# A change to a kernel

A Trainium2 kernel in raw Bass. Each change is traced through the code before it is run; then its result is given, and at the end why.

## The inputs

From the reference program:

~~~python
kernel_name = 'mk_flamingo_gated_d2_seqx_r4_53ba38'
~~~

The reference program's inputs, by name, type and shape:

~~~text
x: float32 [8, 256, 512]
ctx_2048: float32 [8, 256, 512]
mask_Bx1x2048_fk1: float32 [8, 1, 512]
g_xattn: float32 [2]
g_ffn: float32 [2]
L0_xattn_Wq: float32 [256, 256]
L0_xattn_bq: float32 [256]
L0_xattn_Wk: float32 [256, 256]
L0_xattn_bk: float32 [256]
L0_xattn_Wv: float32 [256, 256]
L0_xattn_bv: float32 [256]
L0_ffn_gate_w: float32 [64, 512]
L0_ffn_wg: float32 [64, 512, 192]
L0_ffn_wu: float32 [64, 512, 192]
L0_ffn_wd: float32 [64, 192, 512]
L1_xattn_Wi: float32 [1536, 16]
L1_xattn_bi: float32 [16]
L1_xattn_Wf: float32 [1536, 16]
L1_xattn_bf: float32 [16]
L1_xattn_ln_scale: float32 [512]
L1_ffn_rn_pre1: float32 [512]
L1_ffn_rn_pre2: float32 [512]
L1_ffn_rn_post1: float32 [512]
L1_ffn_rn_post2: float32 [512]
L1_ffn_rn_post: float32 [512]
L1_ffn_w_gate: float32 [512, 2048]
L1_ffn_w_up: float32 [512, 2048]
L1_ffn_w_down: float32 [2048, 512]
L1_ffn_router_w: float32 [512, 8]
L1_ffn_router_scale: float32 [512]
L1_ffn_per_expert_scale: float32 [8]
L1_ffn_we_gate: float32 [8, 512, 256]
L1_ffn_we_up: float32 [8, 512, 256]
L1_ffn_we_down: float32 [8, 256, 512]
~~~

## The kernel

This version passes the check below. Parts that the changes do not touch are left out, as marked.

~~~python
import numpy as np
import concourse.bass as bass
from concourse import mybir
from contextlib import ExitStack
F32 = mybir.dt.float32
BF16 = mybir.dt.bfloat16
I32 = mybir.dt.int32
U32 = mybir.dt.uint32
ALU = mybir.AluOpType
ACT = mybir.ActivationFunctionType
AX = mybir.AxisListType
P = 128
B, C, T = 8, 256, 512
CT = C // P
NT = B * CT
NTOK = B * C
HC = T // P
NH = 16
class Chain:
    def __init__(self, eng, sem, base=0):
        self.eng, self.sem, self.base, self.n = eng, sem, base, 0
    def __call__(self, ins):
        self.n += 1
        ins.then_inc(self.sem, 1)
        self.eng.wait_ge(self.sem, self.base + self.n)
class Room:
    def __init__(self, nc, ctx, tag):
        self.nc, self.ctx, self.tag, self.sems = nc, ctx, tag, []
        ctx.callback(self.clear)
# ... lines 30 to 33 left out
    def sb(self, name, shape, dt=F32):
        return self.ctx.enter_context(self.nc.sbuf_tensor(f"{self.tag}_{name}", shape, dt))
    def ps(self, name, shape, dt=F32):
        return self.ctx.enter_context(self.nc.psum_tensor(f"{self.tag}_{name}", shape, dt))
    def sem(self, name):
        self.sems.append(self.nc.alloc_semaphore(f"{self.tag}_{name}"))
        return self.sems[-1]
    def block(self):
        return self.ctx.enter_context(self.nc.Block())
# ... lines 43 to 62 stand in the diff
            pool.wait_ge(filled, 1)
            nc.gpsimd.affine_select(out=K["ident"][:], in_=K["ident"][:], compare_op=ALU.not_equal, fill=1.0,
                                    base=0, pattern=[[-1, P]], channel_multiplier=1).then_inc(filled, 1)
        @block.scalar
        def _(act):
            act.wait_ge(gload, 32)
# ... lines 69 to 74 stand in the diff
def row_stats(nc, K, tag, eps, mean, rstd, second=None):
    with ExitStack() as ctx:
        r = Room(nc, ctx, tag)
        ag = r.sb("ag", [P, NT, 2])
        v = r.sb("v", [P, NT])
        dv = r.sem("dv")
        root = r.sem("root")
        ready = r.sem("ready")
        block = r.block()
        @block.vector
        def _(dve):
            c = Chain(dve, dv)
            for i in range(NT):
                ins = nc.vector.bn_aggr(ag[:, i, :], K["bn"][:, i, :])
            c(ins)
# ... lines 90 to 94 left out
            c(nc.vector.tensor_copy(mean[:], ag[:, :, 0]))
            dve.wait_ge(root, 1)
            c(nc.vector.reciprocal(rstd[:], v[:]))
        @block.scalar
        def _(act):
            act.wait_ge(ready, 1)
            nc.scalar.activation(v[:], v[:], ACT.Sqrt).then_inc(root, 1)
HD = 16
GH = 4
NG = NH // GH
NN = B * NG
QROWS = ("h", "h", "m", "h", "l", "m")
KROWS = ("h", "m", "h", "l", "h", "m")
NEG = 1000000.0
MROW = 6 * HD
# ... lines 110 to 121 stand in the diff
    with ExitStack() as outer:
        o = Room(nc, outer, "at")
        mean = o.sb("mean", [P, NT])
# ... lines 125 to 333 stand in the diff
        r = Room(nc, ctx, "sm")
        Q = r.sb("Q", [P, RING, GH, T], BF16)
        Kk = r.sb("K", [P, RING, GH, T], BF16)
        negm = r.sb("negm", [P, 2, GH * HC])
        mrow = r.sb("mrow", [GH * HC, 2, P])
        mrest = r.sb("mrest", [GH * HC, P])
        mparts = r.sb("mparts", [GH * HC, 2, 3, P], BF16)
        Pe = r.sb("P", [P, 4, 2, T])
        Vg = r.sb("Vg", [P, 2, HC, GH, 32])
        O = r.sb("O", [P, 4, T])
        rden = r.sb("rden", [P, T])
        tmb = r.sb("tmb", [P, 2, T])
# ... lines 346 to 352 left out
        made = r.sem("made")
        stacked = [r.sem(f"stacked{u}") for u in range(RING)]
# ... lines 355 to 374 left out
        apart = r.sem("apart")
        block = r.block()
# ... lines 377 to 387 left out
        def _(pool):
            nc.gpsimd.memset(dsel[:], 0.0).then_inc(made, 1)
            nc.gpsimd.memset(sel[:], 0.0).then_inc(made, 1)
            nc.gpsimd.memset(Vg[:], 0.0).then_inc(made, 1)
            pool.wait_ge(made, 3)
            for q in range(2):
                v = dsel[:, q, 64 * q:64 * q + 64].rearrange("p (j d) -> p j d", j=GH)
                nc.gpsimd.affine_select(out=v, in_=v, compare_op=ALU.not_equal, fill=1.0, base=-HD,
                                        pattern=[[-32, GH], [0, HD]], channel_multiplier=1).then_inc(made, 1)
                v = sel[:, q, 64 * q:64 * q + 64].rearrange("p (j d) -> p j d", j=GH)
                nc.gpsimd.affine_select(out=v, in_=v, compare_op=ALU.not_equal, fill=1.0, base=0,
                                        pattern=[[-32, GH], [-1, HD]], channel_multiplier=1).then_inc(made, 1)
            pool.wait_ge(made, 7)
            def step(j, g, u):
                q = j - 1
                if within(q, 0, NN):
# ... lines 404 to 406 left out
                    m, mp = mrow[:, w % 2, :], [mparts[:, w % 2, k, :] for k in range(3)]
                    pool.sem_inc(apart, 1)
                    c(nc.gpsimd.tensor_copy(mp[0], m))
                    c(nc.gpsimd.tensor_tensor(mrest[:], m, mp[0], ALU.subtract))
                    pool.sem_inc(apart, 1)
# ... lines 412 to 417 left out
                    pool.sem_inc(apart, 1)
# ... lines 419 to 421 left out
                    pool.sem_inc(apart, 1)
                    pool.dma_start(Q[MAXROW:NROW, w, :, :].rearrange("p h t -> p (h t)"),
                                   S["mx"][w].rearrange("j k p -> j (k p)")).then_inc(m_rows[w], 16)
                    if within(q, 2, NN):
                        pool.wait_ge(valued, 4 * q - 4)
                    pool.sem_inc(apart, 1)
                    nc.gpsimd.tensor_copy(Vg[:, w % 2, :, :, 0:VW],
                                          V[:, bass.ds(q, 1), :].rearrange("p a (s h w) -> p (a s) h w", s=HC, h=GH))\
                      .then_inc(v_ready, 1)
                if u % 2 == 1 and within(j, 5, NN + 4):
                    i, b = 2 * g + u // 2 - 2, (u // 2) % 2
                    pool.wait_ge(num_read, i + 1)
                    pool.wait_ge(tm_loaded[b], 16 * g)
                    nc.gpsimd.tensor_tensor(res[:, b, :], res[:, b, :], tmb[:, b, :], ALU.mult).then_inc(masked, 1)
                    pool.wait_ge(masked, i + 1)
                    x = X[:, bass.ds(i, 1), :].rearrange("p a t -> p (a t)")
                    nc.gpsimd.tensor_tensor(x, x, res[:, b, :], ALU.add).then_inc(finished, 1)
            steps(pool, step)
# ... lines 440 to 466 stand in the diff
                for u in range(RING):
                    step(RING * g + u, g, u)
            for j in range(NN - RING, NN + 4):
                step(j, j // RING, j % RING)
        STACK = 16 * (12 + 2)
        @block.tensor
        def _(pe):
            pe.wait_ge(made, 7)
            def maxima(n, g, u, half):
                for k in (2 * half, 2 * half + 1):
                    h, t = k // HC, k % HC
                    if k == 0:
                        pe.wait_ge(stacked[u], STACK * g + STACK)
                    if not isinstance(n, int) or n > 0 or k >= 2:
                        pe.wait_ge(m_read, GH * HC * n + k - 1)
# ... lines 482 to 494 left out
            def step(j, g, u):
                n, w = j - 2, (u - 2) % RING
                i = 2 * g + u // 2 - 2
                for half in range(8):
# ... lines 499 to 501 left out
                    if within(n, 0, NN):
                        if half == 0:
                            pe.wait_ge(m_rows[w], 16 * (g + (u - 2) // RING) + 16)
                        if not isinstance(n, int) or n > 0 or half >= 2:
                            pe.wait_ge(exped, 8 * n + half - 1)
# ... lines 507 to 511 left out
                    if half == 1 and within(j - 1, 0, NN):
                        pe.wait_ge(m_read, GH * HC * j)
# ... lines 514 to 519 left out
                        nc.tensor.transpose(ps_x[0:GH * HC, 0:P], negm[:, (u - 1) % 2, :], ident[:]).then_inc(m_turned, 1)
# ... lines 521 to 600 left out
def route(nc, io, X, K, S, tag, E, TOP, logit_w, mean, rstd, table, slots, dense=None, scale=None, owner=None):
    ident = K["ident"]
    per_tile = owner is None
    with ExitStack() as ctx:
        r = Room(nc, ctx, tag)
        wraw = r.sb("wraw", [P, HC, E])
# ... lines 607 to 609 left out
        xn = r.sb("xn", [P, T])
# ... lines 611 to 633 left out
        first = r.sb("first", [P, slots, 2], I32)
# ... lines 635 to 643 left out
        made = r.sem("made")
        loaded = r.sem("loaded")
# ... lines 646 to 648 left out
        normed = r.sem("normed")
        stored = r.sem("stored")
# ... lines 651 to 663 left out
        dv = r.sem("dv")
        apart = r.sem("apart")
        block = r.block()
# ... lines 667 to 757 left out
        def _(act):
            with act.Fori(0, NT) as i:
                act.wait_ge(turned, i + 1)
                nc.scalar.activation(xnT[:], ps_t[:], ACT.Copy).then_inc(xT_ready, 1)
                act.wait_ge(top_ready, i + 1)
                nc.scalar.activation(e8[:], m8[:, 0:TOP], ACT.Exp, bias=nm[:, 0:1]).then_inc(e_ready, 1)
# ... lines 764 to 867 left out
PER_TILE_STEPS = {True: 20, False: 18}
def experts(nc, io, S, tag, I, blocks, table, wg, wu, wd, func, pre, owner=None):
    IC = I // 2
    RING = 4
# ... lines 872 to 887 left out
        ident = r.sb("id", [P, P])
# ... lines 889 to 892 left out
        made = r.sem("made")
# ... lines 894 to 908 left out
        apart = r.sem("apart")
        block = r.block()
# ... lines 911 to 1072 left out
def moe0(nc, io, X, K, S):
    gate = K["gate"]
    E = io["m0_gate_w"].shape[0]
    with ExitStack() as outer:
        o = Room(nc, outer, "m0")
        mean = o.sb("mean", [P, NT])
        rstd = o.sb("rstd", [P, NT])
# ... lines 1080 to 1086 left out
        loaded = [r.sem(f"loaded{k}") for k in range(8)]
        summed = r.sem("summed")
        added = r.sem("added")
        block = r.block()
        @block.sync
        def _(sp):
            for i in range(2 * NT):
                if i >= 8:
                    sp.wait_ge(added, i // 2 - 3)
                sp.dma_start(y[:, i % 8, :], S[f"y{i % 2}"][i // 2 * P:i // 2 * P + P]).then_inc(loaded[i % 8], 16)
        @block.gpsimd
        def _(pool):
            for i in range(NT):
                a, b = 2 * i % 8, 2 * i % 8 + 1
                for k in (a, b):
                    pool.wait_ge(loaded[k], 16 * (2 * i // 8) + 16)
                nc.gpsimd.tensor_tensor(y[:, a, :], y[:, a, :], y[:, b, :], ALU.add).then_inc(summed, 1)
        @block.vector
        def _(dve):
            for i in range(NT + 1):
                if i < NT:
                    dve.wait_ge(summed, i + 1)
                    nc.vector.scalar_tensor_tensor(out=X[:, i, :], in0=y[:, 2 * i % 8, :], scalar=gate[:, 2:3],
                                                   in1=X[:, i, :], op0=ALU.mult, op1=ALU.add).then_inc(added, 1)
                if i > 0:
                    dve.wait_ge(added, i)
                    nc.vector.bn_stats(K["bn"][:, i - 1, :], X[:, i - 1, :])
DH = T // NH
# ... lines 1115 to 1118 left out
LN_EPS = 1e-6
# ... lines 1120 to 1122 left out
        mean = o.sb("mean", [P, NT])
        rstd = o.sb("rstd", [P, NT])
# ... lines 1125 to 1130 left out
    ident = K["ident"]
# ... lines 1132 to 1136 left out
        wraw = r.sb("wraw", [P, 2, HC, G2])
        brow = r.sb("brow", [P, G2])
        ones = r.sb("ones", [P, C])
        xn = r.sb("xn", [P, 2, T])
# ... lines 1141 to 1156 left out
        made = r.sem("made")
        wload = r.sem("wload")
        summed = r.sem("summed")
        c_in = [r.sem(f"c_in{u}") for u in range(4)]
        normed = r.sem("normed")
# ... lines 1162 to 1165 left out
        kept = [r.sem(f"kept{u}") for u in range(4)]
# ... lines 1167 to 1176 left out
        dv = r.sem("dv")
        block = r.block()
# ... lines 1179 to 1193 left out
        def _(pool):
            nc.gpsimd.memset(ones[:], 1.0).then_inc(made, 1)
# ... lines 1196 to 1205 left out
            def load(i, g, u):
                if not isinstance(i, int) or i >= 4:
                    sp.wait_ge(c_turned, i - 3)
                sp.dma_start(cx[:, u, :], ctx_t[i]).then_inc(c_in[u], 16)
# ... lines 1210 to 1276 left out
            def norm(i, g, u):
                if not isinstance(i, int) or i >= 2:
                    dve.wait_ge(q_turned, i - 1)
                nc.vector.tensor_scalar(xn[:, u % 2, :], X[:, bass.ds(i, 1), :].rearrange("p a t -> p (a t)"),
                                        mean[:, bass.ds(i, 1)], rstd[:, bass.ds(i, 1)],
                                        ALU.subtract, ALU.mult).then_inc(normed, 1)
# ... lines 1283 to 1313 left out
def mix(nc, io, X, K, S, acol, en):
    gate = K["gate"]
    with ExitStack() as ctx:
# ... lines 1317 to 1324 left out
        Cm = r.sb("C", [P, 4, SW])
# ... lines 1326 to 1333 left out
        made = r.sem("made")
# ... lines 1335 to 1348 left out
        apart = r.sem("apart")
        block = r.block()
        def batches(eng, batch):
            for n in range(2):
                batch(n, 0, n)
            with eng.Fori(1, B // 2 - 1) as g:
                for u in range(2):
                    batch(2 * g + u, g, u)
            for n in range(B - 2, B):
                batch(n, n // 2, n % 2)
        def past(n, k):
            return not isinstance(n, int) or n >= k
# ... lines 1361 to 1425 left out
            def batch(n, g, u):
                for pair in range(NH // 2):
                    if pair + 1 < NH // 2:
                        scores(n, g, u, pair + 1)
                    elif not (isinstance(n, int) and n == B - 1):
                        scores(n + 1, g + u, 1 - u, 0)
                    values(n, g, u, pair)
# ... lines 1433 to 1436 left out
            def batch(n, g, u):
                act.wait_ge(masked, n + 1)
                for h in range(NH):
                    if past(n, 1) or h >= 8:
                        act.wait_ge(c_ready, NH * n + h - 7)
                    bh = NH * n + h
                    nc.scalar.activation(D[:, h % 8, 0:C], D0[:, u, h, 0:C], ACT.Exp, bias=acol[:, 0, 0, bass.ds(bh, 1)])
                    nc.scalar.activation(D[:, h % 8, C:SW], D0[:, u, h, C:SW], ACT.Exp,
                                         bias=acol[:, 0, 1, bass.ds(bh, 1)]).then_inc(d_ready, 1)
                    if h == ROOT_AT and past(n, 1):
                        act.wait_ge(var_ready, n)
                        nc.scalar.activation(rs[:], st[:], ACT.Sqrt).then_inc(root, 1)
# ... lines 1449 to 1452 left out
        def _(dve):
# ... lines 1454 to 1458 left out
            def finish(n, g, u, k):
# ... lines 1460 to 1487 left out
                elif k == 9:
                    ins = nc.vector.tensor_reduce(st[:], sq[:], AX.X, ALU.add)
                elif k == 10:
                    ins = nc.vector.tensor_scalar(st[:], st[:], 1.0 / DH, LN_EPS, ALU.mult, ALU.add)
                elif k == 11:
                    dve.sem_inc(var_ready, 1)
                    ins = nc.vector.tensor_tensor(h2, h2, lnb[:].unsqueeze(1).broadcast_to([P, CT, T]), ALU.mult)
                elif k == 12:
                    dve.wait_ge(root, n + 1)
                    ins = nc.vector.reciprocal(rs[:], rs[:])
                elif k == 13:
                    ins = nc.vector.tensor_tensor(hv[:], hv[:], rs[:].unsqueeze(2).broadcast_to(wide), ALU.mult)
                elif k == 14:
                    ins = nc.vector.scalar_tensor_tensor(out=x, in0=h2, scalar=gate[:, 1:2], in1=x,
                                                         op0=ALU.mult, op1=ALU.add)
                else:
                    t = bass.ds(CT * n + k - 15, 1)
                    ins = nc.vector.bn_stats(K["bn"][:, t, :].rearrange("p a s -> p (a s)"),
                                             X[:, t, :].rearrange("p a t -> p (a t)"))
                ins.then_inc(df, 1)
            def batch(n, g, u):
# ... lines 1509 to 1532 left out
def dense_ffn(nc, io, S, dT):
    I = io["f1_w_gate"].shape[1]
# ... lines 1535 to 1537 left out
    with ExitStack() as ctx:
# ... lines 1539 to 1554 left out
        stored = [r.sem("stored_a"), r.sem("stored_d")]
        credit = r.sem("credit")
        block = r.block()
# ... lines 1558 to 1607 left out
        def _(act):
            with act.Fori(0, NG4) as q:
                for ic in range(IC):
                    act.wait_ge(up, IC * q + ic + 1)
                    nc.scalar.activation(g[:, ic % 2, :], ps_g[:, ic % 2, :], ACT.Gelu_apprx_tanh).then_inc(acted, 1)
                act.wait_ge(down, IC * q + IC)
                for t in (0, 2):
                    act.wait_ge(stored[0], 32 * q + 8 * t + 16)
                    nc.scalar.activation(out[:, 0, :], ps_o[:, t, :], ACT.Copy).then_inc(copied[0], 1)
        @block.vector
        def _(dve):
            dve.sem_inc(credit, 2)
            with dve.Fori(0, NG4) as q:
                for ic in range(IC):
                    dve.wait_ge(acted, IC * q + ic + 1)
                    dve.wait_ge(credit, IC * q + ic + 1)
                    nc.vector.tensor_tensor(h[:, ic % 2, :], g[:, ic % 2, :], ps_u[:, ic % 2, :], ALU.mult)\
                      .then_inc(h_ready, 1)
                dve.wait_ge(down, IC * q + IC)
                for t in (1, 3):
                    dve.wait_ge(stored[1], 32 * q + 8 * (t - 1) + 16)
                    nc.vector.tensor_copy(out[:, 1, :], ps_o[:, t, :]).then_inc(copied[1], 1)
        @block.gpsimd
        def _(pool):
            with pool.Fori(0, NG4) as q:
                for ic in range(IC):
                    pool.wait_ge(down, IC * q + ic + 1)
                    pool.sem_inc(credit, 1)
def ffn1(nc, io, X, K, S, out):
    gate = K["gate"]
    E = io["f1_router_w"].shape[1]
    with ExitStack() as outer:
        o = Room(nc, outer, "f1")
        dT = o.sb("dT", [P, HC, NTOK])
        with ExitStack() as inner:
            o2 = Room(nc, inner, "f1s")
            mean = o2.sb("mean", [P, NT])
            rstd = o2.sb("rstd", [P, NT])
# ... lines 1646 to 1651 left out
    with ExitStack() as outer:
# ... lines 1653 to 1673 left out
        stored = r.sem("stored")
        dv = r.sem("dv")
        block = r.block()
        @block.sync
        def _(sp):
            for i in range(NT):
# ... lines 1680 to 1682 left out
                for k, (dst, src) in enumerate(((m[:, i, :], S["y0"]), (m1[:, i % 4, :], S["y1"]))):
                    sp.dma_start(dst, src[i * P:i * P + P]).then_inc(m_in[i % 4], 16)
                sp.dma_start(d[:, i, :], S["dn"][i]).then_inc(d_in[i % 4], 16)
            for k, w in enumerate(("f1_rn_post1", "f1_rn_post2", "f1_rn_post")):
                sp.dma_start(post[:, k, :], row_of(io[w])).then_inc(post_in, 16)
            for i in range(NT):
                sp.wait_ge(finished, i + 1)
                sp.dma_start(out[i], X[:, i, :]).then_inc(stored, 16)
            sp.wait_ge(stored, 16 * NT)
        @block.gpsimd
        def _(pool):
            for i in range(NT):
                pool.wait_ge(m_in[i % 4], 32 * (i // 4) + 32)
                nc.gpsimd.tensor_tensor(m[:, i, :], m[:, i, :], m1[:, i % 4, :], ALU.add).then_inc(m_summed, 1)
            for i in range(NT):
                pool.wait_ge(scaled, 2 * i + 2)
                nc.gpsimd.tensor_tensor(d[:, i, :], d[:, i, :], m[:, i, :], ALU.add).then_inc(summed, 1)
            for i in range(NT):
                pool.wait_ge(last_scaled, i + 1)
                nc.gpsimd.tensor_tensor(X[:, i, :], X[:, i, :], d[:, i, :], ALU.add).then_inc(finished, 1)
        @block.scalar
        def _(act):
            n = 0
            def square(src, total):
# ... lines 1707 to 1709 left out
                nc.scalar.activation(junk[:], src, ACT.Square, accum_out=total).then_inc(squared, 1)
# ... lines 1711 to 1724 left out
        def _(dve):
# ... lines 1726 to 1732 left out
            for i in range(NT):
                for k, v in enumerate((d, m)):
# ... lines 1735 to 1742 left out
            for i in range(NT):
                nc.vector.scalar_tensor_tensor(out=d[:, i, :], in0=d[:, i, :], scalar=rt2[:, i:i + 1],
                                               in1=post[:, 2, :], op0=ALU.mult, op1=ALU.mult).then_inc(last_scaled, 1)
RMS_EPS = 1e-6
BLOCKS1 = (2 * NTOK - 8) // P + 8
def scratch(nc):
# ... lines 1749 to 1760 stand in the diff
    dram("table0", [P, 64, 2], I32)
    dram("nm", [B * NH, C])
    dram("qT", [B, P, HC, C])
    dram("cT", [B, P, HC, C])
    dram("table1", [P, BLOCKS1, 2], I32)
    dram("owner", [1, BLOCKS1], I32)
    dram("dn", [NT, P, T])
    return d
def program(nc, io, out):
    with ExitStack() as ctx:
        X = ctx.enter_context(nc.sbuf_tensor("residual", [P, NT, T], F32))
        K = {"ident": ctx.enter_context(nc.sbuf_tensor("ident", [P, P], F32)),
             "gate": ctx.enter_context(nc.sbuf_tensor("gate", [P, 4], F32)),
# ... lines 1774 to 1780 stand in the diff
        ffn1(nc, io, X, K, S, out.rearrange("b (c p) t -> (b c) p t", p=P))
_NAMES = {
    "x": "x", "ctx": "ctx_2048", "mask": "mask_Bx1x2048_fk1", "g_xattn": "g_xattn", "g_ffn": "g_ffn",
    "Wq": "L0_xattn_Wq", "bq": "L0_xattn_bq", "Wk": "L0_xattn_Wk", "bk": "L0_xattn_bk", "Wv": "L0_xattn_Wv",
    "bv": "L0_xattn_bv", "m0_gate_w": "L0_ffn_gate_w", "m0_wg": "L0_ffn_wg", "m0_wu": "L0_ffn_wu",
# ... lines 1786 to 1799 left out
    arrays, io = {}, {}
# ... lines 1801 to 1803 left out
        io[short] = nc.dram_tensor(f"in_{name}", a.shape, _mybir.dt.from_np(a.dtype), kind="ExternalInput").ap()
# ... lines 1805 to 1808 left out
~~~

## The check

Each version is built for the chip and then run in the instruction-level simulator with its race detector on. The run must end, and the outputs must be finite and agree with the reference within bounds. A version can fail by a data race, a semaphore race, a deadlock, NaN or inf, wrong values, a read of memory that it has not written, or a refusal by the build. The simulator fills memory that was never written with NaN and refuses most reads of bytes that still belong to an earlier tile.

## Change 1, to the kernel above

~~~diff
--- before.py
+++ after.py
@@ -43,20 +43,42 @@
 def row_of(vector):
     n = vector.shape[0]
     return vector.rearrange("(a n) -> a n", a=1).broadcast_to([P, n])
-def start(nc, x_dram, X, K):
+def start(nc, x_dram, mask, X, K, S):
     with ExitStack() as ctx:
         r = Room(nc, ctx, "in")
         graw = r.sb("graw", [P, 4])
         loaded = [r.sem(f"loaded{i}") for i in range(NT)]
         filled = r.sem("filled")
         gload = r.sem("gload")
+        m = r.sb("m", [B, T])
+        a = r.sb("a", [B, T])
+        rest = r.sb("rest", [B, T])
+        mp = r.sb("mp", [B, 3, T], BF16)
+        ap = r.sb("ap", [B, 3, T], BF16)
+        one = r.sb("one", [B, 3, T], BF16)
+        mload = r.sem("mload")
+        dv = r.sem("dv")
+        split = r.sem("split")
+        stored = r.sem("stored")
         block = r.block()
         @block.sync
         def _(sp):
+            sp.dma_start(m[:], mask).then_inc(mload, 16)
             sp.dma_start(graw[:, 0:2], row_of(K["g_xattn"])).then_inc(gload, 16)
             sp.dma_start(graw[:, 2:4], row_of(K["g_ffn"])).then_inc(gload, 16)
             for i in range(NT):
                 sp.dma_start(X[:, i, :], x_dram[i]).then_inc(loaded[i], 16)
+            sp.wait_ge(split, 1)
+            n = 0
+            part = {"h": 0, "m": 1, "l": 2}
+            for rows, dst, src in ((QROWS, S["mq"], ap), (KROWS, S["mk"], mp)):
+                for k, w in enumerate(rows):
+                    sp.dma_start(dst[:, k, :], src[:, part[w], :]).then_inc(stored, 16)
+                tail = one if dst is S["mq"] else ap
+                sp.dma_start(dst[:, 6:9, :], tail[:]).then_inc(stored, 16)
+                n += len(rows) + 1
+            sp.dma_start(S["mk"][:, 9:12, :], one[:]).then_inc(stored, 16)
+            sp.wait_ge(stored, 16 * (n + 1))
         @block.gpsimd
         def _(pool):
             nc.gpsimd.memset(K["ident"][:], 0.0).then_inc(filled, 1)
@@ -69,6 +91,13 @@
             nc.scalar.activation(K["gate"][:], graw[:], ACT.Tanh)
         @block.vector
         def _(dve):
+            c = Chain(dve, dv)
+            nc.vector.memset(one[:], 1.0)
+            dve.wait_ge(mload, 16)
+            c(nc.vector.tensor_scalar(a[:], m[:], -1.0, NEG, ALU.add, ALU.mult))
+            split3(nc.vector, c, [mp[:, j, :] for j in range(3)], rest[:], m[:])
+            split3(nc.vector, c, [ap[:, j, :] for j in range(3)], rest[:], a[:])
+            dve.sem_inc(split, 1)
             for i in range(NT):
                 dve.wait_ge(loaded[i], 16)
                 nc.vector.bn_stats(K["bn"][:, i, :], X[:, i, :])
@@ -110,12 +139,11 @@
 MAXROW = MROW + 9
 NROW = MAXROW + 3
 VW = HD + 1
-def split3(dve, nc, chain, parts, rest, src):
-    chain(nc.vector.tensor_copy(parts[0], src))
-    chain(nc.vector.tensor_tensor(rest, src, parts[0], ALU.subtract))
-    chain(nc.vector.tensor_copy(parts[1], rest))
-    chain(nc.vector.tensor_tensor(rest, rest, parts[1], ALU.subtract))
-    chain(nc.vector.tensor_copy(parts[2], rest))
+def split3(engine, chain, parts, rest, src):
+    chain(engine.tensor_copy(parts[0], src))
+    chain(engine.tensor_tensor(rest, src, parts[0], ALU.subtract))
+    chain(engine.tensor_copy(parts[1], rest))
+    chain(engine.tensor_tensor(parts[2], rest, parts[1], ALU.subtract))
 def attention(nc, io, X, K, S):
     ident, gate = K["ident"], K["gate"]
     mask8 = io["mask"].rearrange("b a t -> (b a) t")
@@ -125,209 +153,219 @@
         rstd = o.sb("rstd", [P, NT])
         V = o.sb("V", [P, NN, HC * GH * VW])
         row_stats(nc, K, "at_st", 1e-5, mean, rstd)
-        with ExitStack() as ctx:
-            r = Room(nc, ctx, "mk")
-            m = r.sb("m", [B, T])
-            a = r.sb("a", [B, T])
-            rest = r.sb("rest", [B, T])
-            mp = r.sb("mp", [B, 3, T], BF16)
-            ap = r.sb("ap", [B, 3, T], BF16)
-            one = r.sb("one", [B, 3, T], BF16)
-            loaded = r.sem("loaded")
-            dv = r.sem("dv")
-            split = r.sem("split")
-            stored = r.sem("stored")
-            block = r.block()
-            @block.vector
-            def _(dve):
-                c = Chain(dve, dv)
-                c(nc.vector.memset(one[:], 1.0))
-                dve.wait_ge(loaded, 16)
-                c(nc.vector.tensor_scalar(a[:], m[:], -1.0, NEG, ALU.add, ALU.mult))
-                split3(dve, nc, c, [mp[:, j, :] for j in range(3)], rest[:], m[:])
-                split3(dve, nc, c, [ap[:, j, :] for j in range(3)], rest[:], a[:])
-                dve.sem_inc(split, 1)
-            @block.sync
-            def _(sp):
-                sp.dma_start(m[:], mask8).then_inc(loaded, 16)
-                sp.wait_ge(split, 1)
-                n = 0
-                part = {"h": 0, "m": 1, "l": 2}
-                for rows, dst, src in ((QROWS, S["mq"], ap), (KROWS, S["mk"], mp)):
-                    view = dst.rearrange("(b g) r t -> b g r t", g=NG)
-                    for g in range(NG):
-                        for k, w in enumerate(rows):
-                            sp.dma_start(view[:, g, k, :], src[:, part[w], :]).then_inc(stored, 16)
-                            n += 1
-                        tail = one if dst is S["mq"] else ap
-                        sp.dma_start(view[:, g, 6:9, :], tail[:]).then_inc(stored, 16)
-                        n += 1
-                        if dst is S["mk"]:
-                            sp.dma_start(view[:, g, 9:12, :], one[:]).then_inc(stored, 16)
-                            n += 1
-                view = S["mrep"].rearrange("(b c) t -> b c t", c=CT)
+        project(nc, io, X, K, S, mean, rstd, V)
+        attend(nc, io, X, K, S, V)
+def project(nc, io, X, K, S, mean, rstd, V):
+    ident = K["ident"]
+    mask8 = io["mask"].rearrange("b a t -> (b a) t")
+    with ExitStack() as ctx:
+        r = Room(nc, ctx, "pj")
+        wraw = r.sb("wraw", [P, 3, CT, C])
+        wT = r.sb("wT", [P, 3, CT, C])
+        bcol = r.sb("bcol", [P, 2, CT])
+        bvb = r.sb("bvb", [P, C])
+        smc = r.sb("smc", [P, B * HC])
+        tmb = r.sb("tmb", [P, 2, T])
+        src = r.sb("src", [P, 2, CT, T])
+        xn = r.sb("xn", [P, 2, CT, T])
+        full = r.sb("full", [P, CT, 2, T])
+        rest = r.sb("rest", [P, 2, T])
+        parts = r.sb("parts", [P, CT, 2, 3, T], BF16)
+        vt = r.sb("vt", [P, 4, C])
+        pt = r.ps("pt", [P, 2, 512])
+        pq = r.ps("pq", [P, 2, 512])
+        pv = r.ps("pv", [P, 4, 512])
+        wload = r.sem("wload")
+        bload = r.sem("bload")
+        transposed = r.sem("transposed")
+        evacuated = r.sem("evacuated")
+        in_loaded = [r.sem(f"in_loaded{u}") for u in range(2)]
+        normed = r.sem("normed")
+        projected = r.sem("projected")
+        proj_read = r.sem("proj_read")
+        vproj = r.sem("vproj")
+        vread = r.sem("vread")
+        v_done = r.sem("v_done")
+        made = r.sem("made")
+        dv = r.sem("dv")
+        pv_steps = r.sem("pv_steps")
+        full_ready = [r.sem("full_q"), r.sem("full_k")]
+        q_split = r.sem("q_split")
+        k_split = r.sem("k_split")
+        kept = [r.sem("kept_q"), r.sem("kept_k")]
+        apart = r.sem("apart")
+        block = r.block()
+        ctx_v = io["ctx"].rearrange("b (c p) t -> b p c t", p=P)
+        def past(b, k):
+            return not isinstance(b, int) or b >= k
+        def batches(eng, batch):
+            for b in range(2):
+                batch(b, 0, b)
+            with eng.Fori(1, B // 2) as g:
+                for u in range(2):
+                    batch(2 * g + u, g, u)
+        @block.sync
+        def _(sp):
+            for k, w in enumerate(("Wq", "Wk", "Wv")):
+                sp.dma_start(wraw[:, k, :, :], io[w].rearrange("(c p) n -> p c n", p=P)).then_inc(wload, 16)
+            def load(b, g, u):
+                if past(b, 2):
+                    sp.wait_ge(proj_read, 4 * b - 4)
+                    sp.wait_ge(vproj, HC * b - HC)
+                sp.dma_start(src[:, u, :, :], ctx_v[b]).then_inc(in_loaded[u], 16)
+                sp.dma_start(tmb[:, u, :], mask8[bass.ds(b, 1)].broadcast_to([P, T])).then_inc(in_loaded[u], 16)
+                if isinstance(b, int) and b == 0:
+                    for k, w in enumerate(("bq", "bk")):
+                        sp.dma_start(bcol[:, k, :], io[w].rearrange("(c p) -> p c", p=P),
+                                     allow_slow_non_contiguous=True).then_inc(bload, 16)
+                    sp.dma_start(bvb[:], row_of(io["bv"])).then_inc(bload, 16)
+                    sp.dma_start(smc[:], io["mask"].rearrange("b a (c p) -> p (b a c)", p=P),
+                                 allow_slow_non_contiguous=True).then_inc(bload, 16)
+            batches(sp, load)
+        @block.scalar
+        def _(act):
+            with act.Fori(0, B) as b:
                 for ct in range(CT):
-                    sp.dma_start(view[:, ct, :], m[:]).then_inc(stored, 16)
+                    for k, name, done in ((0, "qs", q_split), (1, "ks", k_split)):
+                        act.wait_ge(done, CT * b + ct + 1)
+                        act.dma_start(S[name][CT * b + ct].rearrange("j p t -> p j t"), parts[:, ct, k, :, :])\
+                           .then_inc(kept[k], 16)
+            for k in range(2):
+                act.wait_ge(kept[k], 16 * CT * B)
+        @block.tensor
+        def _(pe):
+            pe.wait_ge(wload, 16 * 3)
+            n = 0
+            for k in range(3):
+                for co in range(CT):
+                    if n >= 2:
+                        pe.wait_ge(evacuated, n - 1)
+                    for ci in range(CT):
+                        last = nc.tensor.transpose(pt[:, n % 2, ci * P:ci * P + P],
+                                                   wraw[:, k, co, ci * P:ci * P + P], ident[:])
+                    last.then_inc(transposed, 1)
                     n += 1
-                sp.wait_ge(stored, 16 * n)
-        with ExitStack() as ctx:
-            r = Room(nc, ctx, "pj")
-            wraw = r.sb("wraw", [P, 3, CT, C])
-            wT = r.sb("wT", [P, 3, CT, C])
-            bcol = r.sb("bcol", [P, 2, CT])
-            bvb = r.sb("bvb", [P, C])
-            smc = r.sb("smc", [P, B, HC])
-            tmb = r.sb("tmb", [P, 2, T])
-            src = r.sb("src", [P, 2, CT, T])
-            xn = r.sb("xn", [P, 2, CT, T])
-            full = r.sb("full", [P, 2, T])
-            rest = r.sb("rest", [P, 2, T])
-            parts = r.sb("parts", [P, 2, 2, 3, T], BF16)
-            vt = r.sb("vt", [P, 2, C])
-            pt = r.ps("pt", [P, 2, 512])
-            pq = r.ps("pq", [P, 2, 512])
-            pv = r.ps("pv", [P, 2, 512])
-            wload = r.sem("wload")
-            transposed = r.sem("transposed")
-            evacuated = r.sem("evacuated")
-            in_loaded = [r.sem(f"in_loaded{u}") for u in range(2)]
-            in_free = [r.sem(f"in_free{u}") for u in range(2)]
-            src_free = [r.sem(f"src_free{u}") for u in range(2)]
-            normed = r.sem("normed")
-            projected = r.sem("projected")
-            proj_free = r.sem("proj_free")
-            vproj = r.sem("vproj")
-            vfree = r.sem("vfree")
-            vpart = r.sem("vpart")
-            dv = r.sem("dv")
-            split_done = [r.sem(f"split_done{u}") for u in range(2)]
-            split_stored = [r.sem(f"split_stored{u}") for u in range(2)]
-            block = r.block()
-            ctx_v = io["ctx"].rearrange("b (c p) t -> b p c t", p=P)
-            @block.sync
-            def _(sp):
-                for k, w in enumerate(("Wq", "Wk", "Wv")):
-                    sp.dma_start(wraw[:, k, :, :], io[w].rearrange("(c p) n -> p c n", p=P)).then_inc(wload, 16)
-                for k, w in enumerate(("bq", "bk")):
-                    for c in range(CT):
-                        sp.dma_start(bcol[:, k, c:c + 1], io[w].rearrange("(c p a) -> c p a", p=P, a=1)[c])\
-                          .then_inc(wload, 16)
-                sp.dma_start(bvb[:], row_of(io["bv"])).then_inc(wload, 16)
-                for b in range(B):
-                    for c in range(HC):
-                        sp.dma_start(smc[:, b, c:c + 1],
-                                     io["mask"][b, 0].rearrange("(c p a) -> c p a", p=P, a=1)[c]).then_inc(wload, 16)
-                with sp.Fori(0, B // 2) as i:
-                    for u in range(2):
-                        b = 2 * i + u
-                        sp.wait_ge(in_free[u], i + 1)
-                        sp.wait_ge(src_free[u], i + 1)
-                        sp.dma_start(src[:, u, :, :], ctx_v[b]).then_inc(in_loaded[u], 16)
-                        sp.dma_start(tmb[:, u, :], mask8[bass.ds(b, 1)].broadcast_to([P, T])).then_inc(in_loaded[u], 16)
-            @block.gpsimd
-            def _(pool):
+            pe.wait_ge(evacuated, n)
+            def batch(b, g, u):
+                pe.wait_ge(in_loaded[u], 32 * g + 32)
+                pe.wait_ge(normed, b + 1)
+                for ct in range(CT):
+                    for k, rhs in enumerate((xn, src)):
+                        j = 2 * ct + k
+                        if past(b, 1) or j >= 2:
+                            pe.wait_ge(proj_read, 4 * b + j - 1)
+                        for c in range(CT):
+                            last = nc.tensor.matmul(pq[:, k, :], wT[:, k, c, ct * P:ct * P + P],
+                                                    rhs[:, u, c, :], start=(c == 0), stop=(c == CT - 1))
+                        last.then_inc(projected, 1)
+                    for s in (2 * ct, 2 * ct + 1):
+                        if past(b, 1):
+                            pe.wait_ge(vread, HC * b + s - 3)
+                        for c in range(CT):
+                            last = nc.tensor.matmul(pv[:, s, 0:C], src[:, u, c, s * P:s * P + P],
+                                                    wT[:, 2, c, :], start=(c == 0), stop=(c == CT - 1))
+                        last.then_inc(vproj, 1)
+            batches(pe, batch)
+        @block.gpsimd
+        def _(pool):
+            nc.gpsimd.memset(V[:], 1.0).then_inc(made, 1)
+            def batch(b, g, u):
+                for ct in range(CT):
+                    c = Chain(pool, pv_steps, 4 * (CT * b + ct))
+                    pool.wait_ge(full_ready[1], CT * b + ct + 1)
+                    if past(b, 1):
+                        pool.wait_ge(kept[1], 16 * (CT * (b - 1) + ct + 1))
+                    p = [parts[:, ct, 1, j, :] for j in range(3)]
+                    pool.sem_inc(apart, 1)
+                    c(nc.gpsimd.tensor_copy(p[0], full[:, ct, 1, :]))
+                    c(nc.gpsimd.tensor_tensor(rest[:, 1, :], full[:, ct, 1, :], p[0], ALU.subtract))
+                    pool.sem_inc(apart, 1)
+                    c(nc.gpsimd.tensor_copy(p[1], rest[:, 1, :]))
+                    c(nc.gpsimd.tensor_tensor(p[2], rest[:, 1, :], p[1], ALU.subtract))
+                    pool.sem_inc(k_split, 1)
+            batches(pool, batch)
+        @block.vector
+        def _(dve):
+            n = 0
+            for k in range(3):
+                for co in range(CT):
+                    dve.wait_ge(transposed, n + 1)
+                    nc.vector.tensor_scalar(wT[:, k, :, co * P:co * P + P],
+                                            pt[:, n % 2, 0:CT * P].rearrange("p (c n) -> p c n", c=CT),
+                                            HD ** -0.5 if k == 0 else 1.0, None, ALU.mult).then_inc(evacuated, 1)
+                    n += 1
+            dve.wait_ge(bload, 16 * 4)
+            first = Chain(dve, dv)
+            first(nc.vector.tensor_scalar(bcol[:, 0, :], bcol[:, 0, :], HD ** -0.5, None, ALU.mult))
+            dve.wait_ge(made, 1)
+            def norm(b, g, u):
+                if past(b, 2):
+                    dve.wait_ge(proj_read, 4 * b - 4)
+                for ct in range(CT):
+                    ins = nc.vector.tensor_scalar(xn[:, u, ct, :],
+                                                  X[:, bass.ds(CT * b + ct, 1), :].rearrange("p a t -> p (a t)"),
+                                                  mean[:, bass.ds(CT * b + ct, 1)], rstd[:, bass.ds(CT * b + ct, 1)],
+                                                  ALU.subtract, ALU.mult)
+                ins.then_inc(normed, 1)
+            def batch(b, g, u):
+                if isinstance(b, int) and b == 0:
+                    norm(0, 0, 0)
+                dve.wait_ge(in_loaded[u], 32 * g + 32)
+                for ct in range(CT):
+                    for k in range(2):
+                        j = 2 * ct + k
+                        dve.wait_ge(projected, 4 * b + j + 1)
+                        if past(b, 1):
+                            dve.wait_ge((q_split, k_split)[k], CT * (b - 1) + ct + 1)
+                        nc.vector.scalar_tensor_tensor(out=full[:, ct, k, :], in0=pq[:, k, :],
+                                                       scalar=bcol[:, k, ct:ct + 1], in1=tmb[:, u, :],
+                                                       op0=ALU.add, op1=ALU.mult).then_inc(proj_read, 1)
+                        dve.wait_ge(proj_read, 4 * b + j + 1)
+                        dve.sem_inc(full_ready[k], 1)
+                    if past(b, 1):
+                        dve.wait_ge(kept[0], 16 * (CT * (b - 1) + ct + 1))
+                    f, p = full[:, ct, 0, :], [parts[:, ct, 0, j, :] for j in range(3)]
+                    q = Chain(dve, dv, 1 + 4 * (CT * b + ct))
+                    a, z = 2 * ct, 2 * ct + 1
+                    def add_bias(s):
+                        dve.wait_ge(vproj, HC * b + s + 1)
+                        nc.vector.tensor_tensor(vt[:, s, :], pv[:, s, 0:C], bvb[:], ALU.add).then_inc(vread, 1)
+                    def times_mask(s):
+                        dve.wait_ge(vread, HC * b + s + 1)
+                        dst = V[:, bass.ds(NG * b, NG), s * GH * VW:(s + 1) * GH * VW]\
+                            .rearrange("p g (h w) -> p g h w", h=GH)[:, :, :, 0:HD]
+                        nc.vector.tensor_scalar(dst, vt[:, s, :].rearrange("p (g h w) -> p g h w", g=NG, h=GH),
+                                                smc[:, bass.ds(HC * b + s, 1)], None, ALU.mult).then_inc(v_done, 1)
+                    def start(ins):
+                        ins.then_inc(dv, 1)
+                        q.n += 1
+                    def ended():
+                        dve.wait_ge(dv, q.base + q.n)
+                    start(nc.vector.tensor_copy(p[0], f))
+                    add_bias(a)
+                    ended()
+                    start(nc.vector.tensor_tensor(rest[:, 0, :], f, p[0], ALU.subtract))
+                    add_bias(z)
+                    ended()
+                    start(nc.vector.tensor_copy(p[1], rest[:, 0, :]))
+                    times_mask(a)
+                    ended()
+                    start(nc.vector.tensor_tensor(p[2], rest[:, 0, :], p[1], ALU.subtract))
+                    times_mask(z)
+                    ended()
+                    dve.sem_inc(q_split, 1)
+                    if ct == 0 and not (isinstance(b, int) and b == B - 1):
+                        norm(b + 1, g + u, 1 - u)
+            for b in range(2):
+                batch(b, 0, b)
+            with dve.Fori(1, B // 2 - 1) as g:
                 for u in range(2):
-                    pool.sem_inc(in_free[u], 1)
-                    pool.sem_inc(src_free[u], 1)
-                    pool.sem_inc(split_stored[u], 16)
-                pool.sem_inc(proj_free, 2)
-                pool.sem_inc(vfree, 2)
-            qs_v = [S[k].rearrange("n j d h t -> n h d j t") for k in ("qs", "ks")]
-            @block.scalar
-            def _(act):
-                with act.Fori(0, B) as b:
-                    for ct in range(CT):
-                        act.wait_ge(split_done[ct], b + 1)
-                        for k in range(2):
-                            for hh in range(8):
-                                n = 4 * b + (ct * 8 + hh) // GH
-                                act.dma_start(qs_v[k][n, hh % GH], parts[HD * hh:HD * hh + HD, ct, k, :, :])\
-                                   .then_inc(split_stored[ct], 16)
-                for ct in range(CT):
-                    act.wait_ge(split_stored[ct], 256 * B + 16)
-            @block.tensor
-            def _(pe):
-                pe.wait_ge(wload, 16 * (3 + 4 + 1 + B * HC))
-                n = 0
-                for k in range(3):
-                    for co in range(CT):
-                        if n >= 2:
-                            pe.wait_ge(evacuated, n - 1)
-                        for ci in range(CT):
-                            last = nc.tensor.transpose(pt[:, n % 2, ci * P:ci * P + P],
-                                                       wraw[:, k, co, ci * P:ci * P + P], ident[:])
-                        last.then_inc(transposed, 1)
-                        n += 1
-                pe.wait_ge(evacuated, n)
-                with pe.Fori(0, B // 2) as i:
-                    for u in range(2):
-                        b = 2 * i + u
-                        pe.wait_ge(in_loaded[u], 32 * i + 32)
-                        pe.wait_ge(normed, b + 1)
-                        for ct in range(CT):
-                            for k, rhs in enumerate((xn, src)):
-                                pe.wait_ge(proj_free, 4 * b + 2 * ct + k + 1)
-                                for c in range(CT):
-                                    last = nc.tensor.matmul(pq[:, k, :], wT[:, k, c, ct * P:ct * P + P],
-                                                            rhs[:, u, c, :], start=(c == 0), stop=(c == CT - 1))
-                                last.then_inc(projected, 1)
-                        for s in range(HC):
-                            pe.wait_ge(vfree, 4 * b + s + 1)
-                            for c in range(CT):
-                                last = nc.tensor.matmul(pv[:, s % 2, 0:C], src[:, u, c, s * P:s * P + P],
-                                                        wT[:, 2, c, :], start=(c == 0), stop=(c == CT - 1))
-                            last.then_inc(vproj, 1)
-                        pe.wait_ge(vfree, 4 * b + HC + 2)
-                        pe.sem_inc(src_free[u], 1)
-            @block.vector
-            def _(dve):
-                n = 0
-                for k in range(3):
-                    for co in range(CT):
-                        dve.wait_ge(transposed, n + 1)
-                        nc.vector.tensor_copy(wT[:, k, :, co * P:co * P + P],
-                                              pt[:, n % 2, 0:CT * P].rearrange("p (c n) -> p c n", c=CT))\
-                          .then_inc(evacuated, 1)
-                        n += 1
-                per = CT + CT * 2 * (2 + 5) + HC * 2
-                first = Chain(dve, dv)
-                first(nc.vector.memset(V[:], 1.0))
-                with dve.Fori(0, B // 2) as i:
-                    c = Chain(dve, dv, 1 + i * (2 * per))
-                    for u in range(2):
-                        b = 2 * i + u
-                        for ct in range(CT):
-                            tile = CT * b + ct
-                            c(nc.vector.tensor_scalar(xn[:, u, ct, :], X[:, tile, :],
-                                                      mean[:, bass.ds(tile, 1)], rstd[:, bass.ds(tile, 1)],
-                                                      ALU.subtract, ALU.mult))
-                        dve.sem_inc(normed, 1)
-                        dve.wait_ge(in_loaded[u], 32 * i + 32)
-                        for ct in range(CT):
-                            dve.wait_ge(split_stored[ct], 256 * b + 16)
-                            for k in range(2):
-                                dve.wait_ge(projected, 4 * b + 2 * ct + k + 1)
-                                c(nc.vector.tensor_scalar(full[:, k, :], pq[:, k, :], bcol[:, k, ct:ct + 1],
-                                                          HD ** -0.5 if k == 0 else 1.0, ALU.add, ALU.mult))
-                                dve.sem_inc(proj_free, 1)
-                                c(nc.vector.tensor_tensor(full[:, k, :], full[:, k, :], tmb[:, u, :], ALU.mult))
-                                split3(dve, nc, c, [parts[:, ct, k, j, :] for j in range(3)],
-                                       rest[:, k, :], full[:, k, :])
-                            dve.sem_inc(split_done[ct], 1)
-                        dve.sem_inc(in_free[u], 1)
-                        for s in range(HC):
-                            dve.wait_ge(vproj, 4 * b + s + 1)
-                            c(nc.vector.tensor_tensor(vt[:, s % 2, :], pv[:, s % 2, 0:C], bvb[:], ALU.add))
-                            dve.sem_inc(vfree, 1)
-                            dst = V[:, bass.ds(4 * b, NG), s * GH * VW:(s + 1) * GH * VW]\
-                                .rearrange("p g (h w) -> p g h w", h=GH)[:, :, :, 0:HD]
-                            c(nc.vector.tensor_scalar(
-                                dst, vt[:, s % 2, :].rearrange("p (g h w) -> p g h w", g=NG, h=GH),
-                                smc[:, bass.ds(b, 1), s:s + 1].rearrange("p a b -> p (a b)"), None, ALU.mult))
-                    assert c.n == 2 * per
-        attend(nc, io, X, K, S, V)
+                    batch(2 * g + u, g, u)
+            for b in range(B - 2, B):
+                batch(b, b // 2, b % 2)
 def attend(nc, io, X, K, S, V):
     ident, gate = K["ident"], K["gate"]
+    mask8 = io["mask"].rearrange("b a t -> (b a) t")
     RING = 4
     NI = NN // 2
     with ExitStack() as ctx:
@@ -440,27 +478,30 @@
             pool.wait_ge(finished, NI)
         @block.sync
         def _(sp):
-            def load(q, w):
+            def load(q, w, tile, b):
+                half = slice(w % 2 * GH * HD, (w % 2 + 1) * GH * HD)
                 for k in range(6):
                     for dst, name, rows in ((Q, "qs", QROWS), (Kk, "ks", KROWS)):
                         part = {"h": 0, "m": 1, "l": 2}[rows[k]]
-                        sp.dma_start(dst[HD * k:HD * k + HD, w, :, :], S[name][q, part]).then_inc(stacked[w], 16)
+                        sp.dma_start(dst[HD * k:HD * k + HD, w, :, :],
+                                     S[name][tile, part, half, :].rearrange("(h d) t -> d h t", d=HD))\
+                          .then_inc(stacked[w], 16)
                 for dst, name, rows in ((Q, "mq", 9), (Kk, "mk", 12)):
                     sp.dma_start(dst[MROW:MROW + rows, w, :, :],
-                                 S[name][q].unsqueeze(1).broadcast_to([rows, GH, T])).then_inc(stacked[w], 16)
+                                 S[name][b].unsqueeze(1).broadcast_to([rows, GH, T])).then_inc(stacked[w], 16)
             for q in range(RING):
-                load(q, q)
+                load(q, q, q // 2, 0)
             def step(j, g, u):
                 if u % 2 == 0 and within(j, 4, NN + 4):
                     i, b = 2 * g + u // 2 - 2, (u // 2) % 2
                     if within(i, 2, NI):
                         sp.wait_ge(finished, i - 1)
-                    sp.dma_start(tmb[:, b, :], S["mrep"][bass.ds(i, 1)].broadcast_to([P, T]))\
+                    sp.dma_start(tmb[:, b, :], mask8[bass.ds(g - 1, 1)].broadcast_to([P, T]))\
                       .then_inc(tm_loaded[b], 16)
                 q = j + 2
                 if within(q, RING, NN):
                     sp.wait_ge(scored, 8 * q - 24)
-                    load(q, (u + 2) % RING)
+                    load(q, (u + 2) % RING, 2 * g + u // 2 + 1, g + (u + 2) // RING)
             for j in range(2 * RING):
                 step(j, j // RING, j % RING)
             with sp.Fori(2, NN // RING - 1) as g:
@@ -1749,12 +1790,11 @@
     d = {}
     def dram(name, shape, dt=F32):
         d[name] = nc.dram_tensor(f"scr_{name}", shape, dt, kind="Internal").ap()
-    dram("qs", [NN, 3, HD, GH, T], BF16)
-    dram("ks", [NN, 3, HD, GH, T], BF16)
-    dram("mq", [NN, 9, T], BF16)
-    dram("mk", [NN, 12, T], BF16)
+    dram("qs", [NT, 3, P, T], BF16)
+    dram("ks", [NT, 3, P, T], BF16)
+    dram("mq", [B, 9, T], BF16)
+    dram("mk", [B, 12, T], BF16)
     dram("mx", [4, 3, GH * HC, P], BF16)
-    dram("mrep", [NT, T])
     dram("xg", [NTOK + P, T])
     dram("y0", [NTOK + P, T])
     dram("y1", [NTOK + P, T])
@@ -1774,7 +1814,7 @@
              "bn": ctx.enter_context(nc.sbuf_tensor("bn", [P, NT, 6], F32)),
              "g_xattn": io["g_xattn"], "g_ffn": io["g_ffn"]}
         S = scratch(nc)
-        start(nc, io["x"].rearrange("b (c p) t -> (b c) p t", p=P), X, K)
+        start(nc, io["x"].rearrange("b (c p) t -> (b c) p t", p=P), io["mask"].rearrange("b a t -> (b a) t"), X, K, S)
         attention(nc, io, X, K, S)
         moe0(nc, io, X, K, S)
         mlstm(nc, io, X, K, S)
~~~

### Trace

1. The diff, in order.
- `start` gains mask work: buffers `m, a, rest, mp, ap, one`; semaphores `mload, dv, split, stored`; stores into `S["mq"]` and `S["mk"]`.
- `split3` loses an argument and writes `parts[2]` directly by a subtract.
- The projection becomes `project`: `full` is per `ct`, `pv` has four banks, the K split moves to gpsimd, and stores are counted by `kept[0]` and `kept[1]`.
- `attend` loads from `[tile, part, half, :]` and takes `tmb` from `mask8`.
- `scratch` reshapes `qs, ks, mq, mk` and drops `mrep`.

2. `start` counts. Each pass of the loop issues 6 + 1 stores, so n = 14. One more goes to `[:, 9:12, :]`, and the wait is 16 * 15 for 15 DMAs, which agrees. Is `one` complete before it is stored? The memset has no increment, but later DVE instructions in the same strict FIFO are waited through `dv` before `dve.sem_inc(split, 1)`. The nine `split`-chain instructions each wait on the one before. `dst[:, k, :]` is [8, 512] against `src[:, part[w], :]` of [8, 512]. All of it lands before the block ends, by `sp.wait_ge(stored, 16 * (n + 1))`.

3. `split3`: the last subtract takes fp32 and bf16 from SBUF and writes bf16 to SBUF, and its value equals the old subtract plus copy. Legal.

4. PSUM in `project`: `pt` takes 2 banks, `pq` 2, `pv` 4, in all 8 of 8. The new SBUF buffers come to about 70 KB per partition, beside X and V of about 34 KB each. There is room.

5. Loads. `load(2)` waits for `proj_read >= 4` and `vproj >= 4`, which is all of batch 0; `load(7)` waits for 24, batches 0 to 5. `in_loaded[u]` receives 32 per visit and is read at `32 * g + 32`; b = 7 gives 128, the fourth visit. Slots have separate semaphores, and a reload comes only after the slot's previous load was waited for. `bload` is 4 DMAs, waited for as 64. `smc` groups b (step 512) and c (step 128), which merge into column 4b + c, the column `HC * b + s` reads.

6. TensorE. Projection 4b + j uses bank k. The previous user is 4b + j - 2, and the wait is `4 * b + j - 1`: for b = 0, j = 2 that is 1; for b = 7, j = 3 it is 30. Both are right. `pv` bank s waits for `vread >= 4b + s - 3`, that is, use s of the batch before. Evacuation of `pt` waits for n - 1. `xn[u]` is rewritten by `norm(b + 1)` after `proj_read >= 4b`, so batch b - 1 has been read.

7. DVE counts. `first` gives dv = 1, then each (b, ct) adds four through `start`; base 1 + 4(2b + ct) agrees. On gpsimd, four chained steps with base 4(2b + ct) agree. `full[:, ct, 1]` is overwritten only after `k_split >= 2(b - 1) + ct + 1`, which follows the pool's last read. `V` is touched after `made`, and `vt` is reused a batch later, after DVE's own waits on `dv` and `proj_read` for its later instructions. The scale moves to `wT` and to `bcol[:, 0]`, so (scaled product + scaled bias) * mask equals the old value. `tensor_scalar` on `wT` reads one PSUM input, and the new `scalar_tensor_tensor` one PSUM and one SBUF tensor: legal.

8. Deadlock? ACT waits q(0,0), k(0,0), q(0,1), k(0,1). DVE in batch b needs `kept` and `k_split` of batch b - 1 only; the pool needs `kept[1]` of batch b - 1 only. No engine waits for a later step of itself.

9. `kept`. ACT issues `act.dma_start(S[name][CT * b + ct]..., parts[:, ct, k, :, :]).then_inc(kept[k], 16)`. One semaphore serves both `ct` slots. Can two of its DMAs be in flight at once? For k = 1: store (0,0) goes after `k_split >= 1`, store (0,1) after `q_split >= 2` and `k_split >= 2`. Neither q(0,1) nor k(0,1) requires that store (0,0) has completed, because `past(0, 1)` is false and no `kept` wait runs in batch 0. ACT itself waits on `kept` only at the very end. So both can be outstanding.

10. The consumer: pool at b = 1, ct = 0 executes `pool.wait_ge(kept[1], 16 * (CT * (b - 1) + ct + 1))`, that is 16, then rewrites `parts[:, 0, 1, 0, :]`. The intended 16 comes from store (0,0). The Trainium skill's DMA page says the 16 are separate increments by independent engines, that completion is not FIFO per issuing engine, and that two DMAs in flight on one semaphore can pass such a wait early; it asks for one semaphore per in-flight slot. So 16 can be made up of, say, 12 from store (0,0) and 4 from store (0,1), with the first still reading `parts`.

11. Does anything else close it? `full_ready[1] >= 3` comes from DVE, which at (1, ct = 0) waits for `k_split >= 1` and `projected`: compute only. DVE has the same form: `dve.wait_ge(kept[0], 16 * (CT * (b - 1) + ct + 1))`, before `tensor_copy(p[0], f)`. A middle trip, b = 4, ct = 1: the wait is for 128, with stores (3,1) and (4,0) possibly both out. The same ambiguity recurs in each batch after the first. The removed code had `split_stored[ct]`, one per slot, refilled only after it was waited for; that separation is gone. The final `16 * CT * B` = 256 is a full total and sound.

12. `attend`. q = j + 2 with j = 4g + u: tile (j + 2) // 2 = 2g + u // 2 + 1, batch g + (u + 2) // 4, half by w % 2 = q % 2. For q = 4: j = 2, g = 0, u = 2 gives tile 2, batch 1. For q = 31: j = 29, g = 7, u = 1 gives tile 15, batch 7. `tmb` for u = 0 has i = 2g - 2 and for u = 2 has i = 2g - 1, both of batch g - 1. `"(h d) t -> d h t"` restores the old layout, and every reader of the dropped `mrep` shown has been moved.

13. Weighing: arithmetic, space, banks and indices close. What does not close is the shared `kept[k]`, whose intermediate waits can be met by increments of two outstanding stores; the first is at b = 1. The overwrite of `parts` would be the memory side of the same fault, but the ambiguous wait is met first. The doubt left is whether the detector treats stores of one queue as ordered. The forecast is a semaphore race.

Verdict before the run: it fails with a semaphore race (chance of passing: 36 in 100).

### Result

The version failed with a semaphore race.

~~~text
SemaphoreRace: Pool (I-518) waits for semaphore $120 pj_kept_k >= 16, which can be met by Activation (I-315) (incremented it to 16) and also by Activation (I-325) (incremented it to 32): on hardware the wait may pass after either.
~~~

## Trying a fix

Steps 9 to 11 found this fault: `pj_kept_k` is `kept[1]`, and Pool's wait for 16 in batch 1 cannot tell the store of slot 0 (I-315) from that of slot 1 (I-325). `kept[0]` has the same slip. Each operand and `ct` slot needs its own semaphore.

~~~diff
--- before.py
+++ after.py
@@ -193,5 +193,5 @@
         q_split = r.sem("q_split")
         k_split = r.sem("k_split")
-        kept = [r.sem("kept_q"), r.sem("kept_k")]
+        kept = [[r.sem(f"kept_{name}{ct}") for ct in range(CT)] for name in ("q", "k")]
         apart = r.sem("apart")
         block = r.block()
@@ -230,7 +230,8 @@
                         act.wait_ge(done, CT * b + ct + 1)
                         act.dma_start(S[name][CT * b + ct].rearrange("j p t -> p j t"), parts[:, ct, k, :, :])\
-                           .then_inc(kept[k], 16)
+                           .then_inc(kept[k][ct], 16)
             for k in range(2):
-                act.wait_ge(kept[k], 16 * CT * B)
+                for ct in range(CT):
+                    act.wait_ge(kept[k][ct], 16 * B)
         @block.tensor
         def _(pe):
@@ -275,5 +276,5 @@
                     pool.wait_ge(full_ready[1], CT * b + ct + 1)
                     if past(b, 1):
-                        pool.wait_ge(kept[1], 16 * (CT * (b - 1) + ct + 1))
+                        pool.wait_ge(kept[1][ct], 16 * b)
                     p = [parts[:, ct, 1, j, :] for j in range(3)]
                     pool.sem_inc(apart, 1)
@@ -324,5 +325,5 @@
                         dve.sem_inc(full_ready[k], 1)
                     if past(b, 1):
-                        dve.wait_ge(kept[0], 16 * (CT * (b - 1) + ct + 1))
+                        dve.wait_ge(kept[0][ct], 16 * b)
                     f, p = full[:, ct, 0, :], [parts[:, ct, 0, j, :] for j in range(3)]
                     q = Chain(dve, dv, 1 + 4 * (CT * b + ct))
~~~

Before batch b refills a slot, that slot has b stores, so `16 * b` is their full total. Its next store waits for `q_split` or `k_split`, raised only after that wait, so later increments are ordered behind it. The final waits need 16 * 8 on each of four semaphores. Two more semaphores are allocated, which should fit. The main risk is a fault further on, in `project` or in the changed loads of `attend`, that this message hid. Chance of passing: 85 in 100.

The patched version passed the check.

The run confirms that full totals per slot clear the message and that this check finds no second fault behind it; the patched version was not run on a chip. The patch cures the fault: every threshold on `kept[k][ct]` now counts all stores issued on that semaphore so far. No overlap or part of the change is given up; the cost is two more semaphores. The DVE hunk for `kept[0]` was not tested alone. The printed lines show no other place to mend.

## Why change 1 failed

By the Trainium skill's DMA page, a semaphore shared by two DMAs in flight can reach a threshold before the older one has landed. Before the change, `split_stored[ct]` kept the slots apart, and each refill waited for every store counted so far.

The result on a chip can be harmed (not run): Pool's `tensor_copy(p[0], ...)` could overwrite `parts` during the older store's read, and a wrong part would reach `ks`.

The trace in hindsight. The trace's forecast was right, and by the true cause; steps 9 and 10 decided it. Step 11's 128 and 256 recount correctly.

Step 4's bank count is right, but its space figures are off: "The new SBUF buffers come to about 70 KB" recounts to 62,608 bytes per partition in `project`, and "X and V of about 34 KB each" holds for V (34,816) while X is 32,768; the room remains. Step 11's "compute only" omits `dve.wait_ge(in_loaded[u], 32 * g + 32)`, a DMA load; it does not order the stores, so the conclusion stands.

Step 13's doubt is settled: for this wait the detector does not take the increments of these two stores, issued by one engine, as ordered. The patched version's pass bears out the other counts and the loads of `attend` within this check.

To carry over. When a change lets one semaphore count the DMAs of several buffer slots, check for each intermediate wait whether a DMA that it does not count can add to the semaphore without being ordered after the wait or after the increments that the wait counts. If one can, the count does not identify which DMA has landed, even when one engine issues them all.
